# A change to a kernel

A Trainium2 kernel in raw Bass. Each change is traced through the code before it is run; then its result is given, and at the end why.

## The inputs

From the reference program:

~~~python
kernel_name = 'mk_decoder_postln_d1_seqx_r4_041e54'
~~~

The reference program's inputs, by name, type and shape:

~~~text
x: float32 [64, 128, 256]
ctx_1024: float32 [64, 128, 256]
L0_attn_w_in: float32 [768, 256]
L0_attn_w_out: float32 [256, 256]
L0_xattn_Wq: float32 [256, 256]
L0_xattn_bq: float32 [256]
L0_xattn_Wk: float32 [256, 256]
L0_xattn_bk: float32 [256]
L0_xattn_Wv: float32 [256, 256]
L0_xattn_bv: float32 [256]
L0_xattn_Wo: float32 [256, 256]
L0_xattn_bo: float32 [256]
L0_ffn_Wr: float32 [256, 8]
L0_ffn_br: float32 [8]
L0_ffn_W1: float32 [8, 256, 1024]
L0_ffn_b1: float32 [8, 1024]
L0_ffn_W2: float32 [8, 1024, 256]
L0_ffn_b2: float32 [8, 256]
~~~

## The kernel

This version passes the check below. Parts that the changes do not touch are left out, as marked.

~~~python
import concourse.bass as bass
from concourse import mybir
from contextlib import ExitStack
FP32 = mybir.dt.float32
BF16 = mybir.dt.bfloat16
FP32R = mybir.dt.float32r
FP16 = mybir.dt.float16
ALU = mybir.AluOpType
ACT = mybir.ActivationFunctionType
AX = mybir.AxisListType.X
P = 128
D = 256
# ... lines 13 to 25 left out
        last = nc.tensor.matmul(out, pick_l(left, a), pick_r(right, b), start=(start and n == 0), stop=(stop and n == 2))
    return last
def attention_layers(nc, layer_groups, x_in, x_turned, ctx_turned, x1, x2_outs, w_self, w_cross, consts, logits_inputs):
# ... lines 29 to 33 left out
    with ExitStack() as c:
        def sb(name, shape, dt=FP32):
            return c.enter_context(nc.sbuf_tensor(tag + name, shape, dt))
        def sem(name):
            return c.enter_context(nc.semaphore(tag + name))
# ... lines 39 to 115 left out
        def _(sp):
# ... lines 117 to 159 left out
            sp.dma_start(bv[:], w_cross["bv"].rearrange("(a n) -> a n", a=1).to_broadcast([P, D])).then_inc(bias_in, 16)
            sp.dma_start(bo[:], w_cross["bo"].rearrange("(a n) -> a n", a=1).to_broadcast([P, D])).then_inc(bias_in, 16)
            def load_for_logits():
                sp.dma_start(logits_inputs["ident"][:], consts["ident"]).then_inc(logits_inputs["const_in"], 16)
                sp.dma_start(logits_inputs["wr"][:], consts["wr"].rearrange("(t p) n -> p t n", p=P)).then_inc(logits_inputs["const_in"], 16)
                sp.dma_start(logits_inputs["br"][:], consts["br_padded"].rearrange("(p a) -> p a", a=1)).then_inc(logits_inputs["const_in"], 16)
# ... lines 166 to 188 left out
        def _(pe):
# ... lines 190 to 252 left out
            def maxima(k):
# ... lines 254 to 261 left out
                if causal:
                    for part in range(2):
                        for i in range(4):
                            rows = slice(32 * i, 32 * i + 32)
                            keys = (blocks[rows, half].unsqueeze(1).to_broadcast([32, 2, 2, P]) if part == 0 else
                                    inside[rows].unsqueeze(1).to_broadcast([32, 4, P]))
                            nc.tensor.matmul(A[:, i] if part == 0 else A[:, i].rearrange("p n a k -> p (n a) k"),
                                             past[rows, part, :], keys, start=(part == 0), stop=False, skip_group_check=True)
# ... lines 270 to 427 left out
        def _(act):
            def source_hi(g):
# ... lines 430 to 432 left out
                nc.scalar.copy(sT[:, g % 2, 0], turned[:, g % 2]).then_inc(s_hi, 1)
            def turned_x_hi(g, half):
# ... lines 435 to 437 left out
                nc.scalar.copy(xT[:, 0, half, :], B[half][:, :]).then_inc(tx_hi, 1)
            def take_q(g, half):
# ... lines 440 to 442 left out
                for a in range(2):
                    ins = nc.scalar.activation(qp[:, g % 2, half, a, :], B[1][:, :], ACT.Identity,
                                               bias=q_shift[:, half, a:a + 1] if cross(g) else 0.0,
                                               scale=q_scale[layer(g)][:, a:a + 1])
                ins.then_inc(q_done, 1)
            def take_k(g, half):
# ... lines 449 to 451 left out
                else:
                    ins = nc.scalar.copy(kt[:, g % 2, half, :], B[half][:, :])
                ins.then_inc(k_done, 1)
            def take_v(g, i):
# ... lines 456 to 458 left out
                nc.scalar.copy(v[:, g % 2, 2 * i:2 * i + 2, :, 0:DK],
                               B[i][:, :].rearrange("p (n h d) -> p n h d", n=2, h=H)).then_inc(v_done, 1)
            def copy_bank(k):
# ... lines 462 to 464 left out
                nc.scalar.copy(fourth[:, k % 2].rearrange("p c k -> p (c k)"),
# ... lines 466 to 472 left out
            def copy_o(k):
# ... lines 474 to 476 left out
                nc.scalar.copy(oq[:, k % 2, :], C[0][:, :]).then_inc(o_copied, 1)
            def copy_out(u):
# ... lines 479 to 481 left out
                nc.scalar.copy(oT[:, u % 2, 0].rearrange("p t n -> p (t n)"), C[1][:, :]).then_inc(ot_hi, 1)
            def normalise(u):
                act.wait_ge(shift_done, u + 1)
                for n in range(2):
                    ins = nc.scalar.activation(y[:, u % 4, n, :], y[:, u % 4, n, :], ACT.Identity,
                                               bias=shift[:, u % 2, n:n + 1], scale=rstd[:, u % 2, n:n + 1])
# ... lines 488 to 541 left out
        def _(dve):
# ... lines 543 to 546 left out
            def take_v(g, i):
# ... lines 548 to 550 left out
                nc.vector.tensor_tensor(v[:, g % 2, 2 * i:2 * i + 2, :, 0:DK],
                                        B[i][:, :].rearrange("p (n h d) -> p n h d", n=2, h=H),
                                        bv[:, :].rearrange("p (h d) -> p h d", h=H).unsqueeze(1).to_broadcast([P, 2, H, DK]),
# ... lines 554 to 575 left out
            def normalise_set(k):
# ... lines 577 to 587 left out
                nc.vector.tensor_tensor(out, b[:, :, :, 0:DK], den.unsqueeze(3).to_broadcast([P, 2, HEADS_HALF, DK]),
# ... lines 589 to 639 left out
            for b in range(2):
                ins = nc.vector.tensor_copy(m2[:, b], stage[:, 2560:2688].unsqueeze(1).to_broadcast([P, 2, P]))
# ... lines 642 to 681 left out
        def _(pool):
# ... lines 683 to 686 left out
            def add_bias(g):
                pool.wait_ge(tx_full, tx(g, 1) + 1)
                nc.gpsimd.tensor_tensor(x[:, g % XB], x[:, g % XB], bo[:, :].unsqueeze(1).to_broadcast([P, NB, D]), ALU.add).then_inc(xr_ready, 1)
# ... lines 690 to 704 left out
            def split_cross():
# ... lines 706 to 714 left out
                nc.gpsimd.tensor_tensor(q_shift[:], bq[:].unsqueeze(2).to_broadcast([P, HALVES, 2]),
                                        q_scale[1][:].unsqueeze(1).to_broadcast([P, HALVES, 2]), ALU.mult).then_inc(made, 1)
# ... lines 717 to 738 left out
E = 8
# ... lines 740 to 742 left out
LOW_BITS = 16
# ... lines 744 to 752 left out
def inputs_of_logits(nc, c):
    inputs = {"ident": c.enter_context(nc.sbuf_tensor("lg_ident", [P, P], FP32)),
              "wr": c.enter_context(nc.sbuf_tensor("lg_wr", [P, HALVES, E], FP32)),
              "br": c.enter_context(nc.sbuf_tensor("lg_br", [2 * E, 1], FP32)),
              "x2": c.enter_context(nc.sbuf_tensor("lg_x2", [P, LOGIT_LOADS, NB, D], FP32)),
              "const_in": c.enter_context(nc.semaphore("lg_const_in")),
              "x_loaded": [c.enter_context(nc.semaphore(f"lg_x_loaded{i}")) for i in range(LOGIT_LOADS)]}
    return inputs
def logits_block(nc, tiles, rows_dram, sum_dram, inputs, picks, consts):
    groups = tiles // NB
    LOADS = LOGIT_LOADS
    QUARTER = tiles // (groups // NB)
    CH = P // E
    F = tiles * P // CH
# ... lines 767 to 769 left out
    with ExitStack() as c:
        pr = c.enter_context(nc.sbuf_tensor("lg_probs", [P, tiles, E], FP32))
        eq = c.enter_context(nc.sbuf_tensor("lg_eq", [P, tiles, E], FP32))
        cand = c.enter_context(nc.sbuf_tensor("lg_cand", [P, tiles, E], FP32))
        gm = c.enter_context(nc.sbuf_tensor("lg_gm", [P, tiles, E], FP32))
        runs = c.enter_context(nc.sbuf_tensor("lg_runs", [P, TJ, E, CH], FP32))
        col = c.enter_context(nc.sbuf_tensor("lg_col", [P, tiles], FP32))
        col2 = c.enter_context(nc.sbuf_tensor("lg_col2", [P, tiles], FP32))
        gates = c.enter_context(nc.sbuf_tensor("lg_gates", [P, 2, tiles], FP32))
# ... lines 779 to 789 left out
        ident, wr, br, x2, const_in, x_loaded = (inputs[name] for name in ("ident", "wr", "br", "x2", "const_in", "x_loaded"))
# ... lines 791 to 801 left out
        dve_done = c.enter_context(nc.semaphore("lg_dve_done"))
# ... lines 803 to 806 left out
        def _(sp):
# ... lines 808 to 817 left out
            for k in range(tiles // QUARTER):
# ... lines 819 to 822 left out
        def _(pe):
            pe.wait_ge(const_in, 48)
            pe.wait_ge(wr_ready, 1)
            def logits_of(g):
# ... lines 827 to 830 left out
                for part in range(2):
                    for t in range(HALVES):
                        last = nc.tensor.matmul(lb[g % 2][:, :], wr_s[:, t, :, :].rearrange("p a e -> p (a e)"),
                                                xT[:, g % 2, part, t, :],
                                                start=(part == 0 and t == 0), stop=(part == 1 and t == HALVES - 1))
# ... lines 836 to 862 left out
            pe.wait_ge(runs_made, tiles // QUARTER)
# ... lines 864 to 868 left out
        def _(act):
# ... lines 870 to 878 left out
            act.wait_ge(const_in, 48)
            nc.scalar.activation(warm[:], ident[:, 0:1], ACT.Exp)
            for g in range(groups):
# ... lines 882 to 884 left out
                for half in range(HALVES):
                    nc.scalar.copy(xT[:, g % 2, 0, half, :], tb[2 * (g % 2) + half][:, :]).then_inc(a_copied, 1)
# ... lines 887 to 891 left out
            exponential(tiles // QUARTER - 1)
        @block.vector
        def _(dve):
# ... lines 895 to 897 left out
                                        AX, ALU.add).then_inc(b_done, 1)
            n = [0]
            def link(ins):
                n[0] += 1
                ins.then_inc(dve_done, 1)
                dve.wait_ge(dve_done, n[0])
            def wide(a):
                return a.unsqueeze(2).to_broadcast([P, QUARTER, E])
            v = nc.vector
            lower = iota8[:].unsqueeze(1).to_broadcast([P, QUARTER, E])
            def subtract_largest(k):
                ts = slice(k * QUARTER, (k + 1) * QUARTER)
                dve.wait_ge(b_done, (k + 1) * NB)
                link(v.tensor_reduce(col[:, ts], logits[:, ts], AX, ALU.max))
                v.tensor_tensor(pr[:, ts], logits[:, ts], wide(col[:, ts]), ALU.subtract).then_inc(differences, 1)
            def divide(k):
                ts = slice(k * QUARTER, (k + 1) * QUARTER)
                dve.wait_ge(exps, k + 1)
                link(v.tensor_reduce(col2[:, ts], pr[:, ts], AX, ALU.add))
                link(v.reciprocal(col[:, ts], col2[:, ts]))
                link(v.tensor_tensor(pr[:, ts], pr[:, ts], wide(col[:, ts]), ALU.mult))
                link(v.tensor_reduce(gates[:, 0, ts], pr[:, ts], AX, ALU.max))
            def choose(k, kth):
                ts = slice(k * QUARTER, (k + 1) * QUARTER)
                src, chosen = ((pr, first), (gm, second))[kth]
                link(v.tensor_tensor(eq[:, ts], src[:, ts], wide(gates[:, kth, ts]), ALU.is_equal))
                link(v.tensor_tensor(cand[:, ts], eq[:, ts], lower, ALU.mult))
                link(v.tensor_reduce(col[:, ts], cand[:, ts], AX, ALU.min))
                link(v.tensor_tensor(chosen[:, ts], cand[:, ts], wide(col[:, ts]), ALU.is_equal))
                if kth == 0:
                    link(v.scalar_tensor_tensor(gm[:, ts], chosen[:, ts], -2.0, pr[:, ts], ALU.mult, ALU.add))
                    link(v.tensor_reduce(gates[:, 1, ts], gm[:, ts], AX, ALU.max))
            def keep_gates(k):
                ts = slice(k * QUARTER, (k + 1) * QUARTER)
                link(v.tensor_tensor(eq[:, ts], first[:, ts], second[:, ts], ALU.add))
                v.tensor_tensor(logits[:, ts], pr[:, ts], eq[:, ts], ALU.mult).then_inc(gates_made, 1)
                dve.wait_ge(gates_made, k + 1)
                for j in range(TJ):
                    ins = v.scalar_tensor_tensor(runs[:, j, :, k * QUARTER // TJ:(k + 1) * QUARTER // TJ],
                                                 eq[:, ts].rearrange("p (c j) e -> p j e c", j=TJ)[:, j], -1.0,
                                                 logits[:, ts].rearrange("p (c j) e -> p j e c", j=TJ)[:, j], ALU.add, ALU.add)
                ins.then_inc(runs_made, 1)
            nc.vector.memset(zero[:], 0.0)
            dve.wait_ge(const_in, 48)
            link(nc.vector.tensor_copy(wr_s[:, :, 0, :], wr[:]))
            nc.vector.tensor_tensor(wr_s[:, :, 1, :], wr[:], wr_s[:, :, 0, :].bitcast(FP32), ALU.subtract).then_inc(wr_ready, 1)
            for g in range(groups):
                for half in range(HALVES):
                    dve.wait_ge(a_copied, 2 * g + half + 1)
                    nc.vector.tensor_tensor(xT[:, g % 2, 1, half, :], tb[2 * (g % 2) + half][:, :],
                                            xT[:, g % 2, 0, half, :].bitcast(FP32), ALU.subtract).then_inc(d_copied, 1)
                if g >= 2:
                    take(g - 2)
                if g == NB:
                    dve.wait_ge(zeroed, 80)
                    v.tensor_copy(limits_h[:], limits[:])
                    v.tensor_copy(same_h[:], same[:])
                k, step = divmod(g - 1, NB)
                if k >= 1 and step == 0:
                    subtract_largest(k - 1)
                if k >= 1 and step == 1:
                    divide(k - 1)
                    choose(k - 1, 0)
                if k >= 1 and step == 2:
                    choose(k - 1, 1)
                    keep_gates(k - 1)
            take(groups - 2)
            take(groups - 1)
            k = tiles // QUARTER - 1
            subtract_largest(k)
            divide(k)
            choose(k, 0)
            choose(k, 1)
            keep_gates(k)
            dve.wait_ge(b_full, groups + 1)
            v.tensor_copy(gt[:], tb[0][:])
def route_block(nc, tiles, cap, picks, rows_dram, ids, sh, consts):
    LT = -(-cap // P)
    ROWS = E * LT
    dump = ROWS * P
# ... lines 978 to 984 stand in the diff
    CH = P // E
    F = tiles * P // CH
    TJ = F // P
    first, second, gt, same_h, limits_h, gates_stored = (
        picks[name] for name in ("first", "second", "gt", "same_h", "limits_h", "gates_stored"))
    with ExitStack() as c:
        def sb(name, shape, dt=FP32):
            return c.enter_context(nc.sbuf_tensor("rt_" + name, shape, dt))
        def sem(name):
            return c.enter_context(nc.semaphore("rt_" + name))
        cand = sb("cand", [P, tiles, E])
        st = sb("slot_t", [P, tiles, E])
        col = sb("col", [P, tiles])
        same = sb("same", [P, P])
        before = sb("before", [P, P])
        ebase = sb("ebase", [P, 1])
        above = sb("above", [P, F])
        equal = sb("equal", [P, F])
        ones = sb("ones", [P, F])
        sc_a = sb("sc_a", [P, F])
        sc_e = sb("sc_e", [P, F])
        junk = sb("junk", [P, F])
        base = sb("base", [P, 1])
        tries = sb("tries", [P, 3])
        ahead = sb("ahead", [P, 3])
        third = sb("third", [P, STEPS, 3])
        passed = sb("passed", [P, 3])
        kept = sb("kept", [P, 1])
        high = sb("high", [P, F])
        low = sb("low", [P, F])
        key = sb("key", [P, F])
        warm = sb("warm", [P, 1])
        ones_h = sb("ones_h", [P, P], FP16)
        marks = sb("marks", [P, 3, F])
        cnt = sb("cnt", [P, 2, 3], FP16)
        tot = sb("tot", [P, 2])
        off = sb("off", [P, 2])
        need = sb("need", [P, 1])
        slots = sb("slots", [P, Q], I32)
        places = sb("places", [P, 2, Q], I32)
# ... lines 1025 to 1037 stand in the diff
        id_sum = sb("id_sum", [P, ROWS])
        hits = sb("hits", [P, ROWS])
        empty = sb("empty", [P, ROWS])
        xg, x_loaded, xT, chosen, gate, ident, T = (sh[name] for name in ("xg", "x_loaded", "xT", "chosen", "gate", "ident", "T"))
        weights = ((sh["w1_in"], sh["w1"][0], "w1"), (sh["w2_in"], sh["w2"][0], "w2"))
        cleared = sem("cleared")
        bi = c.enter_context(nc.psum_tensor("rt_I", [P, PARTS, ROWS], FP32))
        bt = c.enter_context(nc.psum_tensor("rt_T", [P, G], FP32))
        bc = c.enter_context(nc.psum_tensor("rt_C", [P, G], FP32))
        bn = [c.enter_context(nc.psum_tensor(f"rt_N{i}", [P, G], FP32)) for i in range(2)]
        const_in, dve_done, pe_done, total, tried, low_made = (
            sem(n) for n in ("const_in", "dve_done", "pe_done", "total", "tried", "low_made"))
        counted_dve, counted_act = (sem(n) for n in ("counted_dve", "counted_act"))
        ids_made = sem("ids_made")
        lanes_hit = sem("lanes_hit")
# ... lines 1053 to 1058 stand in the diff
        @block.sync
        def _(sp):
            for dst, name in ((ident, "ident"), (same, "same_expert"), (before, "before"), (ebase, "ebase"),
                              (iota_row, "iota_row"), (tag, "tag"), (part_base, "part_base"), (dummy, "dummy_row")):
                sp.dma_start(dst[:], consts[name]).then_inc(const_in, 16)
            for src, _, name in weights:
                sp.dma_start(src[:], consts[name][0:1].rearrange("a (t p) n -> p (a t) n", p=P)).then_inc(sh["w_in"], 16)
            sp.dma_start(sh["b1"][:, 0], consts["b1"][0:1].rearrange("a (t p) -> p (a t)", p=P),
                         allow_slow_non_contiguous=True).then_inc(sh["small_in"], 16)
            sp.dma_start(sh["b2"][:, 0], consts["b2"][0:1].to_broadcast([P, D])).then_inc(sh["small_in"], 16)
            sp.dma_start(sh["mask"][:, 0], consts["expert_mask"][0:1].to_broadcast([P, E])).then_inc(sh["small_in"], 16)
            sp.wait_ge(gates_stored, 64)
            sp.wait_ge(ids_made, 2)
        @block.scalar
        def _(act):
            nc.scalar.activation(warm[:, 0:1], gt[:, 0:1], ACT.Sign)
            nc.scalar.activation(low[:], gt[:].bitcast(U16).rearrange("p (f a) -> p f a", a=2)[:, :, 0], ACT.Copy,
                                 scale=1.0 / (1 << LOW_BITS)).then_inc(low_made, 1)
            act.wait_ge(cleared, 1)
            for i in range(STEPS):
                act.wait_ge(tried, i + 1)
# ... lines 1080 to 1096 stand in the diff
                nc.scalar.copy(xT[:, 0, 0, half, :widths[0]], T[half][:, 0:widths[0]]).then_inc(sh["x_hi"], 1)
        @block.tensor
        def _(pe):
            pe.wait_ge(cleared, 1)
            for i in range(STEPS):
                nc.tensor.matmul(bn[i % 2][:, 0:3], ones_h[:], limits_h[:], start=True, stop=False)
                pe.wait_ge(counted_act, i + 1)
                pe.wait_ge(counted_dve, i + 1)
                nc.tensor.matmul(bn[i % 2][:, 0:3], same_h[:], cnt[:, i % 2, :], start=False, stop=True).then_inc(total, 1)
            pe.wait_ge(const_in, 128)
            pe.wait_ge(routed, 1)
            nc.tensor.matmul(bc[:, 4:6], before[:], tot[:], start=True, stop=True)
            nc.tensor.matmul(bc[:, 6:8], same[:], tot[:], start=True, stop=True).then_inc(pe_done, 1)
            pe.wait_ge(routed, 2)
            for j in range(TJ):
                last = nc.tensor.matmul(bt[:, j * P:(j + 1) * P], gt[:, j * P:(j + 1) * P], ident[:],
                                        start=True, stop=True, is_transpose=True)
            last.then_inc(pe_done, 1)
# ... lines 1115 to 1125 stand in the diff
            for half in range(HALVES):
                for k, (off, n) in enumerate(tiles_of[0]):
                    last = nc.tensor.matmul(T[half][:, off:off + n], xg[0:n, 0, k, half * P:(half + 1) * P], ident[0:n, 0:n],
                                            start=True, stop=True, is_transpose=True)
                last.then_inc(sh["t_full"], 1)
        @block.vector
        def _(dve):
            n = [0]
            def link(ins):
                n[0] += 1
                ins.then_inc(dve_done, 1)
                dve.wait_ge(dve_done, n[0])
            def wide(a):
                return a.unsqueeze(2).to_broadcast([P, tiles, E])
            v = nc.vector
            v.tensor_copy(high[:], gt[:].bitcast(I16).rearrange("p (f a) -> p f a", a=2)[:, :, 1]).then_inc(tried, 1)
            by_run = "p (c j) e -> p j e c"
            dve.wait_ge(cleared, 1)
            dve.wait_ge(tried, 1)
            def try_bits(i):
                first, final = i in (0, HIGH_STEPS), i in (HIGH_STEPS - 1, STEPS - 1)
                src = high if i < HIGH_STEPS else key
                for j in range(2):
                    with nc.allow_low_precision(reason="whole numbers up to 512"):
                        ins = v.tensor_scalar(marks[:, j, :], src[:], tries[:, j:j + 1], 0.0, ALU.is_lt, ALU.add,
                                              accum_out=cnt[:, i % 2, j:j + 1])
                ins.then_inc(counted_dve, 1)
                if i == EARLY - 2:
                    dve.wait_ge(cleared, 2)
                if first:
                    v.memset(base[:], 0.0)
                    link(v.tensor_copy(ahead[:], third[:, i + 1, :]))
                else:
                    link(v.scalar_tensor_tensor(base[:], kept[:], step_of(i - 1), base[:], ALU.mult, ALU.add))
                    if not final:
                        link(v.tensor_scalar(ahead[:], third[:, i + 1, :], base[:, 0:1], None, ALU.add))
                dve.wait_ge(total, i + 1)
                link(v.tensor_scalar(passed[:], bn[i % 2][:, 0:3], 0.0, 0.0, ALU.is_le, ALU.add, accum_out=kept[:]))
                if final:
                    link(v.scalar_tensor_tensor(base[:], kept[:], step_of(i), base[:], ALU.mult, ALU.add))
                else:
                    v.scalar_tensor_tensor(tries[:], kept[:].to_broadcast([P, 3]), step_of(i), ahead[:], ALU.mult, ALU.add).then_inc(tried, 1)
                    dve.wait_ge(tried, i + 2)
            for i in range(HIGH_STEPS):
                try_bits(i)
            v.tensor_copy(tries[:], third[:, HIGH_STEPS, :])
            dve.wait_ge(low_made, 1)
            v.scalar_tensor_tensor(key[:], high[:], base[:, 0:1], low[:], ALU.subtract, ALU.add).then_inc(tried, 1)
            dve.wait_ge(tried, HIGH_STEPS + 1)
            for i in range(HIGH_STEPS, STEPS):
                try_bits(i)
            t = base[:, 0:1]
            dve.wait_ge(cleared, 3)
            dve.wait_ge(const_in, 128)
            link(v.tensor_scalar(above[:], key[:], t, None, ALU.is_gt))
            link(v.tensor_scalar(equal[:], key[:], t, None, ALU.is_equal))
            link(v.tensor_tensor_scan(sc_a[:], ones[:], above[:], 0.0, ALU.mult, ALU.add))
            link(v.tensor_tensor_scan(sc_e[:], ones[:], equal[:], 0.0, ALU.mult, ALU.add))
            v.tensor_copy(tot[:, 0:1], sc_a[:, F - 1:F])
            link(v.tensor_copy(tot[:, 1:2], sc_e[:, F - 1:F]))
            v.memset(junk[:, 0:1], 0.0).then_inc(routed, 1)
            dve.wait_ge(pe_done, 1)
            link(v.tensor_copy(off[:], bc[:, 4:6]))
            link(v.tensor_scalar(need[:], bc[:, 6:7], -1.0, float(cap), ALU.mult, ALU.add))
            link(v.scalar_tensor_tensor(sc_e[:], sc_e[:], off[:, 1:2], equal[:], ALU.add, ALU.subtract))
            link(v.scalar_tensor_tensor(sc_a[:], sc_a[:], off[:, 0:1], above[:], ALU.add, ALU.subtract))
            link(v.scalar_tensor_tensor(equal[:], sc_e[:], need[:, 0:1], equal[:], ALU.is_lt, ALU.mult))
            link(v.scalar_tensor_tensor(sc_a[:], sc_e[:], need[:, 0:1], sc_a[:], ALU.min, ALU.add))
            link(v.tensor_tensor(equal[:], equal[:], above[:], ALU.add))
            v.scalar_tensor_tensor(gt[:], sc_a[:], ebase[:, 0:1], equal[:], ALU.add, ALU.mult).then_inc(routed, 1)
            dve.wait_ge(pe_done, 2)
            for j in range(TJ):
                ins = v.tensor_copy(st[:].rearrange(by_run, j=TJ)[:, j], bt[:].rearrange("p (j e c) -> p j e c", j=TJ, e=E)[:, j])
            link(ins)
            for kth, picked in enumerate((first, second)):
                link(v.tensor_tensor(cand[:], picked[:], st[:], ALU.mult))
# ... lines 1202 to 1225 stand in the diff
                rs = slice(first_row, end_row)
                link(v.tensor_copy(id_parts[:, :, rs], bi[:, :, rs]))
                link(v.tensor_scalar(found[:, :, rs], id_parts[:, :, rs], 0.0, None, ALU.is_gt))
                v.tensor_reduce(hits[:, rs], found[:, :, rs].rearrange("p a r -> p r a"), AX, ALU.add)
                link(v.tensor_tensor(shifts[:, :, rs], found[:, :, rs],
                                     part_base[:].unsqueeze(2).to_broadcast([P, PARTS, end_row - first_row]), ALU.mult))
                v.tensor_scalar(empty[:, rs], hits[:, rs], 0.0, dummy[:, 0:1], ALU.is_equal, ALU.mult)
                link(v.tensor_tensor(id_parts[:, :, rs], id_parts[:, :, rs], shifts[:, :, rs], ALU.add))
                link(v.tensor_reduce(id_sum[:, rs], id_parts[:, :, rs].rearrange("p a r -> p r a"), AX, ALU.add))
                v.tensor_tensor(ids[:].rearrange("p e b -> p (e b)")[:, rs], id_sum[:, rs], empty[:, rs], ALU.add).then_inc(ids_made, 1)
            for k, (src, dst, _) in enumerate(weights):
                dve.wait_ge(sh["w_hi"], k + 1)
                v.tensor_tensor(dst[:, 1], src[:], dst[:, 0].bitcast(FP32), ALU.subtract).then_inc(sh["w_lo"], 1)
            dve.wait_ge(sh["small_in"], 48)
            dve.wait_ge(x_loaded[0], 16 * parts[0])
            v.tensor_tensor(chosen[:, 0:parts[0], :], xg[:, 0, 0:parts[0], D:D + E],
                            sh["mask"][:, 0, :].unsqueeze(1).to_broadcast([P, parts[0], E]), ALU.mult).then_inc(sh["chosen_ready"], 1)
            dve.wait_ge(sh["chosen_ready"], 1)
            v.tensor_reduce(gate[:, 0, 0:parts[0]], chosen[:, 0:parts[0], :], AX, ALU.add).then_inc(sh["gate_ready"], 1)
            for half in range(HALVES):
                dve.wait_ge(sh["x_hi"], half + 1)
                v.tensor_tensor(xT[:, 0, 1, half, :widths[0]], T[half][:, 0:widths[0]],
                                xT[:, 0, 0, half, :widths[0]].bitcast(FP32), ALU.subtract).then_inc(sh["x_lo"], 1)
        @block.gpsimd
        def _(pool):
            nc.gpsimd.memset(ones_h[:], 1.0)
            for j in range(3):
                nc.gpsimd.memset(tries[:, j:j + 1], (j + 1) * step_of(0) - half_unit(0))
            for steps in (range(1, EARLY), range(EARLY, STEPS)):
                for i in steps:
                    for j in range(3):
                        ins = nc.gpsimd.memset(third[:, i, j:j + 1], (j + 1) * step_of(i) - half_unit(i))
                ins.then_inc(cleared, 1)
            nc.gpsimd.memset(ones[:], 1.0)
            nc.gpsimd.memset(xg[:, :, parts[-1] - 1, :], 0.0).then_inc(cleared, 1)
            pool.wait_ge(cleared, 3)
            pool.wait_ge(gates_stored, 64)
            pool.wait_ge(ids_made, 1)
            for s in range(ROUTED):
                for b, (_, n) in enumerate(tiles_of[s]):
                    at = starts[s] + b
                    nc.gpsimd.indirect_dma_start(xg[0:n, s, b, :], None, rows_dram,
                                                 bass.IndirectOffsetOnAxis(ap=ids[0:n, 0, at:at + 1], axis=0),
                                                 bounds_check=rows_dram.shape[0] - 1).then_inc(x_loaded[s], 16)
XG = 4
NC_CHUNKS = 3
AHEAD = XG - 1
ROUTED = 2
ACT_EARLY = (0, 1)
POOL_GROUPS = (2, 3)
DVE_GROUPS = (14, 15)
OWN_AFTER = (6, 9)
SPARE = 2
def chunks_of(cap):
    LT = -(-cap // P)
    NC = NC_CHUNKS
    used = cap + cap % 2
    parts = [LT // NC] * (NC - 1) + [LT - (NC - 1) * (LT // NC)]
    starts = [sum(parts[:c]) for c in range(NC)]
    widths = [min(used, (starts[c] + parts[c]) * P) - starts[c] * P for c in range(NC)]
    tiles_of = [[(o, min(P, n - o)) for o in range(0, n, P)] for n in widths]
    return NC, parts, starts, widths, tiles_of
def shared_by_route_and_experts(nc, c, cap):
    _, _, _, widths, _ = chunks_of(cap)
    W = max(widths)
    def sb(name, shape, dt=FP32):
        return c.enter_context(nc.sbuf_tensor("ex_" + name, shape, dt))
    def sem(name):
        return c.enter_context(nc.semaphore("ex_" + name))
    sh = {name: sem(name) for name in ("w_in", "small_in", "t_full", "x_hi", "x_lo", "gate_ready", "chosen_ready",
                                       "w_hi", "w_lo")}
    sh["x_loaded"] = [sem(f"x_loaded{i}") for i in range(XG)]
    sh["w1_in"] = sb("w1_in", [P, HALVES, HID])
    sh["w2_in"] = sb("w2_in", [P, HT, D])
    sh["w1"] = [sb("w1_even", [P, 2, HALVES, HID], FP32R)]
    sh["w2"] = [sb("w2_even", [P, 2, HT, D], FP32R)]
    sh["b1"] = sb("b1", [P, 2, HT])
    sh["b2"] = sb("b2", [P, 2, D])
    sh["mask"] = sb("mask", [P, 2, E])
    sh["xg"] = sb("xg", [P, XG, NB, D + E])
# ... lines 1306 to 1311 left out
def experts_block(nc, tiles, cap, rows_dram, ids, sh, sum_dram, out_dram, w, consts):
    LT = -(-cap // P)
# ... lines 1314 to 1318 left out
    with ExitStack() as c:
        def sb(name, shape, dt=FP32):
            return c.enter_context(nc.sbuf_tensor("ex_" + name, shape, dt))
        def sem(name):
            return c.enter_context(nc.semaphore("ex_" + name))
# ... lines 1324 to 1334 left out
        groups = tiles // NB
        stats = sb("stats", [P, tiles + LT, 6])
        mv = sb("mv", [P, tiles + LT, 2])
# ... lines 1338 to 1388 left out
        def own_at(ch):
            return tiles + starts[ch]
# ... lines 1391 to 1397 left out
        def _(sp):
# ... lines 1399 to 1402 left out
            def load_small(e, j):
# ... lines 1404 to 1406 left out
                sp.dma_start(b2[:, j], w["b2"][ix].to_broadcast([P, D])).then_inc(small_in, 16)
                sp.dma_start(mask[:, j], consts["expert_mask"][ix].to_broadcast([P, E])).then_inc(small_in, 16)
# ... lines 1409 to 1429 left out
            for g in range(groups):
                if g in POOL_GROUPS:
                    sp.wait_ge(bulk_made_pool, POOL_GROUPS.index(g) + 1)
                elif g in DVE_GROUPS:
                    sp.wait_ge(bulk_made_dve, DVE_GROUPS.index(g) + 1)
                else:
                    sp.wait_ge(bulk_made_act, act_groups.index(g) + 1)
# ... lines 1437 to 1493 left out
        def _(act):
            def round_x(e, j, ch):
                s = e * NC + ch
                for half in range(HALVES):
# ... lines 1498 to 1500 left out
                    nc.scalar.copy(xT[:, par(j, ch), 0, half, :widths[ch]], T[half][:, 0:widths[ch]]).then_inc(x_hi, 1)
            def round_w(e, j, which):
# ... lines 1503 to 1507 left out
                nc.scalar.copy(dst[j][:, 0], src[:]).then_inc(w_hi, 1)
# ... lines 1509 to 1531 left out
            def normalise_bulk(g):
                act.wait_ge(bulk_rates, g + 1)
                for b in range(NB):
                    t = g * NB + b
                    ins = nc.scalar.activation(space(g)[:, b, :], space(g)[:, b, :], ACT.Identity,
                                               bias=shift[:, t:t + 1], scale=rstd[:, t:t + 1])
                ins.then_inc(bulk_made_act, 1)
            pairwise(act, body)
            def normalise_own(ch):
                act.wait_ge(own_rates, ch + 1)
                for b, (_, n) in enumerate(tiles_of[ch]):
                    at = own_at(ch) + b
                    ins = nc.scalar.activation(total_rows(ch, b, n), total_rows(ch, b, n), ACT.Identity,
                                               bias=shift[0:n, at:at + 1], scale=rstd[0:n, at:at + 1])
# ... lines 1546 to 1554 left out
        def _(dve):
            def gates_of(e, j, ch):
# ... lines 1557 to 1564 left out
                nc.vector.tensor_tensor(chosen[:, 0:nt, :], xg[:, xg_of(s), 0:nt, D:D + E],
                                        mask[:, j, :].unsqueeze(1).to_broadcast([P, nt, E]), ALU.mult).then_inc(chosen_ready, 1)
# ... lines 1567 to 1606 left out
            def take_own(ch, ahead, between):
# ... lines 1608 to 1612 left out
                for b, (_, n) in enumerate(tiles_of[ch]):
                    at = tiles_before(e, ch) + b
                    dve.wait_ge(d_full, at + 1)
                    nc.vector.tensor_tensor(raw[0:n, b, :], Dn[(starts[ch] + b) % 2][0:n, :], b2[0:n, j, :], ALU.add).then_inc(d_done, 1)
                    dve.wait_ge(d_done, at + 1)
# ... lines 1618 to 1640 left out
            def body(e, j, ch):
                nx = shifted(e, j, ch, 1)
                if e == E - 1:
# ... lines 1644 to 1656 left out
                    else:
# ... lines 1658 to 1662 left out
                        take_own(2, (38, 38), ((38, 42), (42, 46), (46, 50), (50, tiles)))
# ... lines 1664 to 1681 left out
            nc.vector.memset(mv[:, tiles + LT - 1, :], 0.0)
            pairwise(dve, body)
        @block.gpsimd
        def _(pool):
            def gather(s):
# ... lines 1687 to 1690 left out
                for b, (_, n) in enumerate(tiles_of[ch]):
                    at = starts[ch] + b
                    nc.gpsimd.indirect_dma_start(xg[0:n, xg_of(s), b, :], None, rows_dram,
                                                 bass.IndirectOffsetOnAxis(ap=ids[0:n, e, at:at + 1], axis=0),
                                                 bounds_check=rows_dram.shape[0] - 1).then_inc(x_loaded[xg_of(s)], 16)
            def scatter(s):
                e, ch = divmod(s, NC)
                pr = s % 2
                for b, (_, n) in enumerate(tiles_of[ch]):
                    at = tiles_before(e, ch) + b
                    waits = [(o_ready, at + 1)]
# ... lines 1702 to 1705 left out
                    at = starts[ch] + b
                    nc.gpsimd.indirect_dma_start(sum_dram, bass.IndirectOffsetOnAxis(ap=ids[0:n, e, at:at + 1], axis=0),
# ... lines 1708 to 1718 left out
            def gather_own(ch):
# ... lines 1720 to 1722 left out
                for b, (_, n) in enumerate(tiles_of[ch]):
                    at = starts[ch] + b
                    nc.gpsimd.indirect_dma_start(total_rows(ch, b, n), None, sum_dram,
                                                 bass.IndirectOffsetOnAxis(ap=ids[0:n, E - 1, at:at + 1], axis=0),
# ... lines 1727 to 1763 left out
            for ch in range(NC):
                pool.wait_ge(own_made, ch + 1)
                for b, (_, n) in enumerate(tiles_of[ch]):
                    at = starts[ch] + b
                    nc.gpsimd.indirect_dma_start(out_dram, bass.IndirectOffsetOnAxis(ap=ids[0:n, E - 1, at:at + 1], axis=0),
                                                 total_rows(ch, b, n), None, bounds_check=out_dram.shape[0] - 1).then_inc(own_stored, 16)
            pool.wait_ge(own_stored, 16 * LT)
def decoder_layer(nc, ins, out):
# ... lines 1772 to 1776 left out
    total = nc.dram_tensor("total", [tokens + P, D], FP32, kind="Internal").ap()
    with ExitStack() as c:
        picks = {"logits": c.enter_context(nc.sbuf_tensor("logits", [P, tokens // P, E], FP32)),
                 "first": c.enter_context(nc.sbuf_tensor("first", [P, tokens // P, E], FP16)),
                 "second": c.enter_context(nc.sbuf_tensor("second", [P, tokens // P, E], FP16)),
                 "gt": c.enter_context(nc.sbuf_tensor("gates_turned", [P, tokens // P * E], FP32)),
                 "same_h": c.enter_context(nc.sbuf_tensor("same_h", [P, P], FP16)),
                 "limits_h": c.enter_context(nc.sbuf_tensor("limits_h", [P, 3], FP16)),
# ... lines 1785 to 1792 left out
def moe(nc, tokens, cap, ins, rows, total, out, picks):
    tiles = tokens // P
    with ExitStack() as c:
        ids = c.enter_context(nc.sbuf_tensor("ids", [P, E, -(-cap // P)], I32))
        sh = shared_by_route_and_experts(nc, c, cap)
        route_block(nc, tiles, cap, picks, rows, ids, sh, ins)
        experts_block(nc, tiles, cap, rows, ids, sh, total, out, {k: ins[k] for k in ("w1", "w2", "b1", "b2")}, ins)
def tables(tokens):
# ... lines 1801 to 1809 left out
    sel_causal = sel.copy()
    for half in range(HALVES):
        for a in range(2):
            for i in range(4):
                rest = slopes[half * HEADS_HALF + 2 * i + a] * pos.astype(np.float32)
                for j in range(3):
                    bits = rest.astype(np.float32).view(np.uint32)
                    part = (bits & np.uint32(0xFFFF0000)).view(np.float32)
                    sel_causal[32 * i + 4 + j, half, a, :] = part
                    rest = rest - part
# ... lines 1820 to 1830 left out
    spread = 13.0
    for i in range(4):
# ... lines 1833 to 1839 left out
        for j in range(P // step):
            own_block = pos // step == j
            past[32 * i + j, 1, :] = np.where(own_block, -10.0 ** (16 - spread * (pos % step)), 0.0)
            inside[32 * i + j, :] = np.where(own_block, 10.0 ** (spread * (pos % step) - 18), 0.0)
# ... lines 1844 to 1846 left out
    before = same * (pos[:, None] < pos[None, :])
# ... lines 1848 to 1854 left out
    return {"ident": np.eye(P, dtype=np.float32), "sel32": sel.reshape(P, G),
# ... lines 1856 to 1859 left out
            "iota_row": np.tile(np.arange(P, dtype=np.float32), (P, 1)), "tag": (np.arange(tokens // P)[None, :] % 16 * P + pos[:, None] + 1).astype(np.float32),
# ... lines 1861 to 1880 left out
    ins, feed = {}, {}
# ... lines 1882 to 1884 left out
        ins[name] = nc.dram_tensor("in_" + name, v.shape, _mybir.dt.from_np(v.dtype), kind="ExternalInput").ap()
# ... lines 1886 to 1889 left out
~~~

## The check

Each version is built for the chip and then run in the instruction-level simulator with its race detector on. The run must end, and the outputs must be finite and agree with the reference within bounds. A version can fail by a data race, a semaphore race, a deadlock, NaN or inf, wrong values, a read of memory that it has not written, or a refusal by the build. The simulator fills memory that was never written with NaN and refuses most reads of bytes that still belong to an earlier tile. The race detector takes semaphore waits and drains, with what follows from them, as order. Queue order serves between TensorE's matmuls and transposes, except in the row-tile case below; on another engine it does not order a compute instruction's write after an earlier compute instruction's read, whatever the distance. It also counts as data races, when nothing orders them, two engines on one PSUM bank and 32-partition quadrant, reads included; two matmuls from different row tiles of one tiling mode into one bank and quadrant; and two Pool instructions in which different Q7 cores both read or both write the same 16 partitions, the cores being counted from each operand's start partition. A wait on an engine's compute instruction covers its earlier compute instructions. Most reads of SBUF or PSUM bytes last written under another tensor's name are refused, padding included.

## Change 1, to the kernel above

~~~diff
--- before.py
+++ after.py
@@ -978,7 +978,8 @@
     BATCH = 16
     PARTS = tiles // BATCH
     _, parts, starts, widths, tiles_of = chunks_of(cap)
-    DVE_TAGS = 4
+    ACT_TAGS = (0, 2, 4)
+    DVE_TAGS = (1, 3, 5, 6, 7)
     RING = 4
     EARLY = 4
     Q = 2 * tiles
@@ -1025,13 +1026,14 @@
         lane_h = sb("lane_h", [P, Q], FP16)
         row_h = sb("row_h", [P, Q], FP16)
         iota_row = sb("iota_row", [P, P])
-        iota_h = sb("iota_h", [P, P], FP16)
+        iota_h = sb("iota_h", [P, P, BATCH], FP16)
         tag = sb("tag", [P, tiles])
+        tag_h = sb("tag_h", [P, tiles], FP16)
         part_base = sb("part_base", [P, PARTS])
         dummy = sb("dummy", [P, 1])
-        hit_lane = sb("hit_lane", [P, RING, BATCH, P], FP16)
-        hit_row = sb("hit_row", [P, RING, BATCH, ROWS], FP16)
-        tagged = sb("tagged", [P, RING, BATCH, ROWS], FP16)
+        hit_lane = sb("hit_lane", [P, RING, P, BATCH], FP16)
+        hit_row = sb("hit_row", [P, RING, ROWS, BATCH], FP16)
+        tagged = sb("tagged", [P, RING, ROWS, BATCH], FP16)
         id_parts = sb("id_parts", [P, PARTS, ROWS])
         found = sb("found", [P, PARTS, ROWS])
         shifts = sb("shifts", [P, PARTS, ROWS])
@@ -1053,6 +1055,7 @@
         rows_hit = sem("rows_hit")
         tags_made = sem("tags_made")
         dve_tags = sem("dve_tags")
+        spread = sem("spread")
         batch_done = sem("batch_done")
         routed = sem("routed")
         block = c.enter_context(nc.Block())
@@ -1080,17 +1083,20 @@
                 with nc.allow_low_precision(reason="whole numbers up to 512"):
                     nc.scalar.activation(marks[:, 2, :], (high if i < HIGH_STEPS else key)[:], ACT.Sign, bias=tries[:, 2:3], scale=-1.0,
                                          accum_out=cnt[:, i % 2, 2:3]).then_inc(counted_act, 1)
+            act.wait_ge(const_in, 128)
+            nc.scalar.copy(tag_h[:], tag[:])
+            nc.scalar.copy(iota_h[:], iota_row[:].unsqueeze(2).to_broadcast([P, P, BATCH])).then_inc(spread, 1)
             act.wait_ge(sh["w_in"], 32)
             for src, dst, _ in weights:
                 nc.scalar.copy(dst[:, 0], src[:]).then_inc(sh["w_hi"], 1)
             for b in range(Q // BATCH):
                 part, kth = divmod(b, 2)
-                if b % DVE_TAGS == DVE_TAGS - 1:
+                if b not in ACT_TAGS:
                     continue
                 act.wait_ge(rows_hit, b + 1)
                 for k in range(BATCH):
                     t = part * BATCH + k
-                    ins = nc.scalar.activation(tagged[:, b % RING, k, :], hit_row[:, b % RING, k, :], ACT.Copy, scale=tag[:, t:t + 1])
+                    ins = nc.scalar.activation(tagged[:, b % RING, :, k], hit_row[:, b % RING, :, k], ACT.Copy, scale=tag[:, t:t + 1])
                 ins.then_inc(tags_made, 1)
             for half in range(HALVES):
                 act.wait_ge(sh["t_full"], half + 1)
@@ -1115,11 +1121,12 @@
             for b in range(Q // BATCH):
                 part, kth = divmod(b, 2)
                 pe.wait_ge(lanes_hit, b + 1)
-                pe.wait_ge(tags_made, b + 1 - (b + 1) // DVE_TAGS)
-                if b % DVE_TAGS == DVE_TAGS - 1:
-                    pe.wait_ge(dve_tags, (b + 1) // DVE_TAGS)
+                if b in ACT_TAGS:
+                    pe.wait_ge(tags_made, ACT_TAGS.index(b) + 1)
+                else:
+                    pe.wait_ge(dve_tags, DVE_TAGS.index(b) + 1)
                 for k in range(BATCH):
-                    last = nc.tensor.matmul(bi[:, part, :], hit_lane[:, b % RING, k, :], tagged[:, b % RING, k, :],
+                    last = nc.tensor.matmul(bi[:, part, :], hit_lane[:, b % RING, :, k], tagged[:, b % RING, :, k],
                                             start=(b % 2 == 0 and k == 0), stop=(b % 2 == 1 and k == BATCH - 1))
                 last.then_inc(batch_done, 1)
             pe.wait_ge(x_loaded[0], 16 * parts[0])
@@ -1202,24 +1209,24 @@
                 link(v.tensor_reduce(col[:], cand[:], AX, ALU.add))
                 link(v.tensor_scalar(slots[:, kth * tiles:(kth + 1) * tiles], col[:], float(dump), None, ALU.add))
             v.tensor_scalar(places[:, 0, :], slots[:], P - 1, None, ALU.bitwise_and)
-            v.tensor_copy(iota_h[:], iota_row[:])
             link(v.tensor_scalar(places[:, 1, :], slots[:], P.bit_length() - 1, None, ALU.logical_shift_right))
             v.tensor_copy(lane_h[:], places[:, 0, :])
             link(v.tensor_copy(row_h[:], places[:, 1, :]))
+            dve.wait_ge(spread, 1)
             for b in range(Q // BATCH):
                 part, kth = divmod(b, 2)
                 qs = slice(kth * tiles + part * BATCH, kth * tiles + (part + 1) * BATCH)
                 at = b % RING
                 if b >= RING:
                     dve.wait_ge(batch_done, b - RING + 1)
-                v.tensor_tensor(hit_row[:, at], row_h[:, qs].unsqueeze(2).to_broadcast([P, BATCH, ROWS]),
-                                iota_h[:, 0:ROWS].unsqueeze(1).to_broadcast([P, BATCH, ROWS]), ALU.is_equal).then_inc(rows_hit, 1)
-                v.tensor_tensor(hit_lane[:, at], lane_h[:, qs].unsqueeze(2).to_broadcast([P, BATCH, P]),
-                                iota_h[:].unsqueeze(1).to_broadcast([P, BATCH, P]), ALU.is_equal).then_inc(lanes_hit, 1)
-                if b % DVE_TAGS == DVE_TAGS - 1:
+                v.tensor_tensor(hit_row[:, at], row_h[:, qs].unsqueeze(1).to_broadcast([P, ROWS, BATCH]),
+                                iota_h[:, 0:ROWS, :], ALU.is_equal).then_inc(rows_hit, 1)
+                v.tensor_tensor(hit_lane[:, at], lane_h[:, qs].unsqueeze(1).to_broadcast([P, P, BATCH]),
+                                iota_h[:], ALU.is_equal).then_inc(lanes_hit, 1)
+                if b in DVE_TAGS:
                     dve.wait_ge(rows_hit, b + 1)
                     v.tensor_tensor(tagged[:, at], hit_row[:, at],
-                                    tag[:, part * BATCH:(part + 1) * BATCH].unsqueeze(2).to_broadcast([P, BATCH, ROWS]),
+                                    tag_h[:, part * BATCH:(part + 1) * BATCH].unsqueeze(1).to_broadcast([P, ROWS, BATCH]),
                                     ALU.mult).then_inc(dve_tags, 1)
             dve.wait_ge(batch_done, Q // BATCH)
             for first_row, end_row in ((0, LT), (LT, ROWS)):
~~~

### Trace

1. The hunks in order:
   - Constants: the integer `DVE_TAGS = 4` becomes `ACT_TAGS = (0, 2, 4)` and `DVE_TAGS = (1, 3, 5, 6, 7)`.
   - Buffers: `iota_h` grows to [P, P, BATCH] FP16 and `tag_h` [P, tiles] FP16 is new. `hit_lane`, `hit_row` and `tagged` put BATCH innermost.
   - Semaphores: `spread` is new.
   - ACT: a wait on `const_in` 128, two copies making `tag_h` and `iota_h`, a new batch filter, strided slices.
   - PE: the waits on `tags_made` and `dve_tags`, and strided operands.
   - DVE: the `iota_h` copy goes, a wait on `spread` comes, and the compares and the tag product take the new layout.

2. Sizes. Do the two tuples cover every batch? `DVE_GROUPS = (14, 15)` as the last groups of NB = 4 tiles points to 16 groups and tiles = 64. "whole numbers up to 512" agrees: F = 64*128/16 = 512. Then Q = 128, Q // BATCH = 8, PARTS = 4. The batches are 0..7, and {0,2,4} with {1,3,5,6,7} hold each once. The remaining uses of the old integer, `b % DVE_TAGS` and `(b + 1) // DVE_TAGS`, are all replaced in the diff.

3. Space. `iota_h` goes from 256 to 4096 bytes per partition and `tag_h` adds 128. The ring buffers keep their element counts. Growth is 3968 bytes; HID and `cap` are not printed, so the total cannot be formed. The visible large route buffers are `hit_lane` at 16 KiB, two rings of at most 16 KiB each (the kernel above already slices `iota_h[:, 0:ROWS]` out of [P, P], which bounds ROWS by 128), nine F-wide tensors at 18 KiB and `marks` at 6 KiB. Nothing printed puts this near 208 KiB.

4. Who writes `tag_h` and `iota_h`? ACT runs `act.wait_ge(const_in, 128)`. SP issues exactly eight DMAs on that semaphore, 8*16 = 128, among them `iota_row` and `tag`, so only the full total satisfies the wait and all data has landed. ACT then writes all 64 columns of `tag_h` and all 128*16 elements of `iota_h`, the second with `.then_inc(spread, 1)`. DVE runs `dve.wait_ge(spread, 1)` before its first read of either. The `tag_h` copy has no increment of its own; the wait on the later ACT instruction covers it. No byte of either tensor is read unwritten.

5. Are those copies legal and exact? Input `iota_row[:].unsqueeze(2).to_broadcast([P, P, BATCH])` has free steps [1,128] and [0,16], and the output matches in shape. Both sides are in SBUF, where ScalarE may write FP16. The largest tag is 15*128 + 127 + 1 = 2048, which FP16 holds exactly, as it does every whole number below it. Lane numbers up to 127 are exact too.

6. Can the wait on `spread` lock up? Before the copies ACT needs `cleared`, each `tried` of the STEPS loop and `const_in`. DVE has given every one of those `tried` increments before it reaches the routing part, and `const_in` depends on SP alone, whose loads come first with no wait. So ACT reaches the copies independently of anything DVE does after `spread`. It closes.

7. The removed `v.tensor_copy(iota_h[:], iota_row[:])` stood between the two `places` writes. The pair is now `places[:, 0]` unlinked and `places[:, 1]` linked. `lane_h` reads `places[:, 0]` after the wait in `link`, which covers the earlier instruction. `lane_h` is likewise covered by the link on `row_h`. No wait went with the removed line.

8. First trips. b=0: DVE writes `hit_row` slot 0 (`rows_hit` 1) and `hit_lane` slot 0 (`lanes_hit` 1), with no tag product. ACT waits for `rows_hit` 1, makes sixteen writes `tagged[:, 0, :, k]`, and the last raises `tags_made` to 1. PE waits for `lanes_hit` 1 and `tags_made` 1. b=1: DVE waits for `rows_hit` 2, writes `tagged` slot 1, `dve_tags` 1; PE waits for `index(1) + 1` = 1. b=2: ACT, `tags_made` 2; PE waits for 2. b=3: DVE, `dve_tags` 2; PE waits for 2.

9. The wrap. b=4, slot 0: DVE waits for `batch_done` 1 before writing `hit_row`. PE batch 0 had waited for `tags_made` 1, so ACT's reads of `hit_row` slot 0 are also finished. ACT writes `tagged` slot 0 only after `rows_hit` 5, which DVE raised after `batch_done` 1. PE's old reads are therefore ordered through DVE. `tags_made` becomes 3 and PE waits for 3.

10. Last trips. b=5, slot 1: `batch_done` 2, whose PE batch waited for `dve_tags` 1, so the DVE read of `hit_row` at b=1 is ordered before its overwrite. b=6, slot 2 passes from ACT to DVE: would ACT's b=2 write or read still be open? DVE waits for `batch_done` 3, PE batch 2 waited for `tags_made` 2, so both are done. b=7, slot 3: `batch_done` 4. The final `dve_tags` is 5, and PE waits for 3, 4 and 5 at b = 5, 6, 7. Each semaphore has one incrementing engine, and every wait follows that engine's order. No cycle appears: batch b needs nothing later than b.

11. Does the DVE product read fresh data? `dve.wait_ge(rows_hit, b + 1)` stands before it, and `rows_hit` rises only with the `hit_row` compare. Its operands are [P, ROWS, BATCH] throughout: `tag_h[:, part*16:(part+1)*16].unsqueeze(1)` repeats over ROWS, so element [r, k] takes tag t = part*16 + k, the same t as ACT's `scale=tag[:, t:t + 1]`. All parts are FP16 in SBUF from the same start partition.

12. The compares: `row_h[:, qs].unsqueeze(1)` varies with k, and `iota_h[:, 0:ROWS, :]` holds r at every k. Element [r, k] is row_h[k] == r, the transpose of the former result; ROWS of at most 128 stays inside `iota_h`. A dump slot gives row ROWS or above, which matches none.

13. PE operands: `hit_lane[:, slot, :, k]` is [128, 128] with an element step of 16, and `tagged[:, slot, :, k]` is [128, ROWS] with the same step. Would a strided stationary operand be refused? The Trainium skill's TensorE page gives fast weight load a column step from -1,023 to 1,024 elements, and 16 lies within it; the partition comes from dim 0. Here these strides only cost time. k=15 ends at the last element of its slot. The product sums over partitions and k as before, and the `start`/`stop` conditions and bank of `bi` are unchanged: each part opens at even b and closes at odd b before the next opens.

14. ACT writes interleaved bytes over sixteen instructions and never reads `tagged`; PE waits for the last. DVE reads `bi` after `batch_done` 8, the last matmul group, so no bank is shared in time.

15. Weighing: no fault was found. The riskiest new access is DVE's first read of `tag_h`, which has no increment of its own; it is closed by `.then_inc(spread, 1)` on the following ACT copy with `dve.wait_ge(spread, 1)`. The next is slot 2 passing from ACT to DVE, closed by `dve.wait_ge(batch_done, b - RING + 1)`. The residual doubt is the unformed SBUF total. The forecast is a pass.

Verdict before the run: it passes the check (chance of passing: 92 in 100).

### Result

The version passed the check. It also gave the right result on a Trainium2 chip.

## Why change 1 passed

A near version deadlocked:

~~~text
DeadlockException: Deadlock detected!
simulate(): machine quiescent with 29 timeline(s) still parked — deadlock:
  core 0 I-21510: parked on SemWait { wait: SyncWait { sync_type: semaphore, id: 199, ant_name: Some("rt_const_in"), wait_mode: sem_ge_imm, wait_value: Some(144), wait_reg: None }, receive_overhead_ns: 8 }
  core 0 I-21643: parked on SemWait { wait: SyncWait { sync_type: semaphore, id: 208, ant_name: Some("rt_lanes_hit"), wait_mode: sem_ge_imm, wait_value: Some(1), wait_reg: None }, receive_overhead_ns: 12 }
[cut]
~~~

From that version to this one:

~~~diff
--- before.py
+++ after.py
@@ -1084,5 +1084,5 @@
                     nc.scalar.activation(marks[:, 2, :], (high if i < HIGH_STEPS else key)[:], ACT.Sign, bias=tries[:, 2:3], scale=-1.0,
                                          accum_out=cnt[:, i % 2, 2:3]).then_inc(counted_act, 1)
-            act.wait_ge(const_in, 144)
+            act.wait_ge(const_in, 128)
             nc.scalar.copy(tag_h[:], tag[:])
             nc.scalar.copy(iota_h[:], iota_row[:].unsqueeze(2).to_broadcast([P, P, BATCH])).then_inc(spread, 1)
~~~

The easiest place to break was the new ACT prologue. It must not copy `tag` or `iota_row` before their loads land, and it must not wait for more than those loads can give. The loop in `block.sync` issues eight DMAs with `.then_inc(const_in, 16)`, so the semaphore ends at 8*16 = 128. `act.wait_ge(const_in, 128)` is therefore both satisfiable and the full total, the same value that PE and DVE wait for.

The near version differs only in `act.wait_ge(const_in, 144)`, which would need a ninth load. Its message shows I-21510 parked on `rt_const_in` at 144. Behind that wait stands the copy with `.then_inc(spread, 1)`, so DVE cannot pass `dve.wait_ge(spread, 1)` and never writes `hit_lane`. I-21643, parked on `rt_lanes_hit` at 1, is likely PE's `pe.wait_ge(lanes_hit, b + 1)` at b = 0.

The deciding rule, that a wait must be reachable by the increments issued, follows from the code's count and is confirmed by the message. That a DMA's data is known to have landed only at its full 16 comes from the Trainium skill's DMA page. In the passing version the tag counts also close: `tags_made` ends at 3 and `dve_tags` at 5, exactly what PE waits for.

The trace in hindsight. The forecast was right. Step 4 decided it with eight DMAs, 8*16 = 128, and step 6 showed that ACT reaches `spread` without needing later DVE work. Steps 8 to 10 close the ring and the tag counts. Step 2 inferred tiles = 64 from `DVE_GROUPS` and "whole numbers up to 512", since the value itself is left out. Step 3 could not form the SBUF total; the pass settles that the space suffices. Step 13 drew the legality of the stationary step of 16 from a range given for fast weight load; the build and the correct result on the chip settle that the strided operands work.

To carry over. When a change adds a wait on a shared load semaphore ahead of a producer's signal, count the DMAs that increment it and check that the threshold equals the total that covers the tiles read; then follow the new signal to every engine behind it.
